# A change to a kernel

A Trainium2 kernel in raw Bass. Each change is traced through the code before it is run; then its result is given, and at the end why.

## The inputs

From the reference program:

~~~python
kernel_name = 'mk_adaln_d4_jaxref_r8_268b33'
~~~

The reference program's inputs, by name, type and shape:

~~~text
L0_attn_x: float32 [4, 1024, 128]
L0_attn_in_proj_w: float32 [128, 512]
L0_attn_conv_w: float32 [256, 4]
L0_attn_conv_b: float32 [256]
L0_attn_x_proj_w: float32 [256, 40]
L0_attn_dt_proj_w: float32 [8, 256]
L0_attn_dt_proj_b: float32 [256]
L0_attn_A_log: float32 [256, 16]
L0_attn_D_param: float32 [256]
L0_attn_out_proj_w: float32 [256, 128]
L0_ffn_controller: float32 [128, 16, 4]
L0_ffn_f1: float32 [128, 16, 4, 64]
L0_ffn_f2: float32 [16, 4, 64, 128]
L0_ffn_bias: float32 [16, 4, 64]
L0_c: float32 [4, 128]
L0_wmod: float32 [128, 768]
L1_attn_Wq: float32 [128, 128]
L1_attn_bq: float32 [128]
L1_attn_Wdown: float32 [128, 32]
L1_attn_bdown: float32 [32]
L1_attn_Wup: float32 [32, 256]
L1_attn_bup: float32 [256]
L1_attn_Wout: float32 [128, 128]
L1_attn_bout: float32 [128]
L1_ffn_Wg: float32 [16, 128]
L1_ffn_bg: float32 [16]
L1_ffn_Wgu: float32 [16, 128, 256]
L1_ffn_bgu: float32 [16, 256]
L1_ffn_Wd: float32 [16, 128, 128]
L1_ffn_bd: float32 [16, 128]
L1_c: float32 [4, 128]
L1_wmod: float32 [128, 768]
L2_attn_Wq: float32 [128, 128]
L2_attn_bq: float32 [128]
L2_attn_Wk: float32 [128, 128]
L2_attn_bk: float32 [128]
L2_attn_Wv: float32 [128, 128]
L2_attn_bv: float32 [128]
L2_attn_Wu: float32 [128, 128]
L2_attn_bu: float32 [128]
L2_attn_Wo: float32 [128, 128]
L2_attn_bo: float32 [128]
L2_attn_scale: float32 [128]
L2_ffn_gate_w: float32 [128, 8]
L2_ffn_w1: float32 [8, 128, 512]
L2_ffn_w2: float32 [8, 512, 128]
L2_c: float32 [4, 128]
L2_wmod: float32 [128, 768]
L3_attn_Wq: float32 [128, 128]
L3_attn_bq: float32 [128]
L3_attn_Wk: float32 [128, 128]
L3_attn_bk: float32 [128]
L3_attn_Wv: float32 [128, 128]
L3_attn_bv: float32 [128]
L3_attn_Wo: float32 [128, 128]
L3_attn_bo: float32 [128]
L3_ffn_ln_g: float32 [128]
L3_ffn_ln_b: float32 [128]
L3_ffn_Wr: float32 [128, 7]
L3_ffn_W1: float32 [7, 128, 512]
L3_ffn_W3: float32 [7, 128, 512]
L3_ffn_W2: float32 [7, 512, 128]
L3_ffn_W1s: float32 [128, 512]
L3_ffn_W3s: float32 [128, 512]
L3_ffn_W2s: float32 [512, 128]
L3_c: float32 [4, 128]
L3_wmod: float32 [128, 768]
~~~

## The kernel

This version passes the check below. Parts that the changes do not touch are left out, as marked.

~~~python
from contextlib import ExitStack
import concourse.bass as bass
from concourse import mybir
from concourse.alu_op_type import AluOpType as ALU
import numpy as np
F32 = mybir.dt.float32
BF16 = mybir.dt.bfloat16
U32 = mybir.dt.uint32
I32 = mybir.dt.int32
ACT = mybir.ActivationFunctionType
AX = mybir.AxisListType
P = 128
BATCH = 4
SEQ = 1024
TOK = BATCH * SEQ
TILE = 512
NT = TOK // TILE
TPB = SEQ // TILE
KT = TOK // P
# ... lines 20 to 22 left out
SA, CA, GA, SB, CB, GB = range(6)
# ... lines 24 to 30 left out
class Chain:
    def __init__(self, eng, sem, per_turn=0, turn=0):
        self.eng, self.sem, self.base, self.n = eng, sem, turn * per_turn, 0
        self.per_turn = per_turn
    def __call__(self, ins):
        self.wait(self.add(ins))
    def add(self, ins):
        self.n += 1
        ins.then_inc(self.sem, 1)
        return self.n
    def wait(self, n):
        self.eng.wait_ge(self.sem, self.base + n)
class Core:
    def __init__(self, nc, ctx, ins):
# ... lines 45 to 47 left out
        def sb(name, shape, dt=F32):
            return ctx.enter_context(nc.sbuf_tensor(name, shape, dt))
# ... lines 50 to 52 left out
        self.mean_w = sb("mean_w", [P, P])
        self.center = sb("center", [P, P])
        self.ident = sb("ident", [P, P])
# ... lines 56 to 63 left out
        self.back = nc.dram_tensor("slots_back", (slots, P), F32, kind="Internal").ap()
# ... lines 65 to 70 left out
        self.ln = {n: ctx.enter_context(nc.semaphore("ln_" + n))
                   for n in ("cent", "sq", "var", "logv", "rstd", "xn", "h")}
def vec(c, name):
    k = VECS.index(name)
    return c.vecs[:, k:k + 1]
def stage_setup(c):
    nc, ins = c.nc, c.ins
    with ExitStack() as s:
# ... lines 79 to 84 left out
        ps = s.enter_context(nc.psum_tensor("mod_ps", [P, LAYERS, 6, BATCH], F32))
# ... lines 86 to 163 left out
def stage_norm(c, src, dst, scale, shift, sync=None, pool_=None):
    nc, base, call = c.nc, c.ln_calls * NT, c.ln_calls
    c.ln_calls += 1
    ln = c.ln
    with ExitStack() as s:
        sq = s.enter_context(nc.sbuf_tensor(f"ln_sq{call}", [P, 2, TILE], F32))
        lv = s.enter_context(nc.sbuf_tensor(f"ln_lv{call}", [P, 4, TILE], F32))
        xn = s.enter_context(nc.sbuf_tensor(f"ln_xn{call}", [P, 2, TILE], F32))
        eps = s.enter_context(nc.sbuf_tensor(f"ln_eps{call}", [P, 1], F32))
# ... lines 173 to 245 left out
LIMIT, ALPHA = 7.0, 1.702
def stage_dispatch(c, tag, experts, index, gates, token, prefetch, of_block=None, logits_bias=False, capacity=None,
# ... lines 248 to 251 left out
    PAIRS = 2 * KT
# ... lines 253 to 255 left out
    both = [P, 2, KT, E]
    full = [P, KT, E]
    small = [P, KT]
    with ExitStack() as s:
        def sb(name, shape, dt=F32):
            return s.enter_context(nc.sbuf_tensor(f"{tag}_{name}", shape, dt))
# ... lines 262 to 272 left out
        gate = sb("gate", [P, 2, KT])
# ... lines 274 to 294 left out
        with nc.Block() as block:
# ... lines 296 to 338 left out
            def _(act):
# ... lines 340 to 347 left out
                for k, ch in enumerate(BY_ACT):
# ... lines 349 to 353 left out
                    for g in range(ch * CH, (ch + 1) * CH):
                        last = nc.scalar.activation(hot_high[:, g, :], hot_high[:, g, :], ACT.Relu,
                                                    bias=number[:, g:g + 1], scale=number_by_block[:, g:g + 1])
# ... lines 357 to 366 left out
            def _(dve):
# ... lines 368 to 374 left out
                tt, ts, stt = nc.vector.tensor_tensor, nc.vector.tensor_scalar, nc.vector.scalar_tensor_tensor
# ... lines 376 to 452 left out
def stage_combine(c, tag, layer, index, gates, back):
    nc = c.nc
    with ExitStack() as s:
# ... lines 456 to 458 left out
        both = s.enter_context(nc.sbuf_tensor(f"{tag}_both", [P, KT, P], F32))
        first_ready, sum_ready, sum_turned, x_ready = (
            s.enter_context(nc.semaphore(f"{tag}_{n}")) for n in ("first_ready", "sum_ready", "sum_turned", "x_ready"))
        before = 16 * 8 * c.mixtures
        c.mixtures += 1
        with nc.Block() as block:
# ... lines 465 to 472 left out
            def _(dve):
                tt, ts, stt = nc.vector.tensor_tensor, nc.vector.tensor_scalar, nc.vector.scalar_tensor_tensor
# ... lines 475 to 505 left out
def stage_moe2(c):
# ... lines 507 to 510 left out
    with ExitStack() as s:
        def sb(name, shape, dt=F32):
            return s.enter_context(nc.sbuf_tensor(f"{tag}_{name}", shape, dt))
# ... lines 514 to 523 left out
        with ExitStack() as s2, nc.Block() as block:
# ... lines 525 to 531 left out
            x_turned, xt_ready, w1_ready, w2_ready, h_mm, g_ready, o_mm, out_ready = (sem(n) for n in (
                "x_turned", "xt_ready", "w1_ready", "w2_ready", "h_mm", "g_ready", "o_mm", "out_ready"))
            before = list(c.fetches)
# ... lines 535 to 647 left out
def stage_moe1(c):
# ... lines 649 to 652 left out
    with ExitStack() as s:
        def sb(name, shape, dt=F32):
            return s.enter_context(nc.sbuf_tensor(f"{tag}_{name}", shape, dt))
# ... lines 656 to 660 left out
        BIAS = E * 3 * P
        bias, part, rest = sb("bias", [P, BIAS // P]), sb("part", [P, 3, BIAS // P], BF16), sb("rest", [P, 2, BIAS // P])
# ... lines 663 to 673 left out
        with ExitStack() as s2, nc.Block() as block:
# ... lines 675 to 682 left out
            gate, sig, up, glu, g = (sb2(n, [P, 2, U, P]) for n in ("gate", "sig", "up", "glu", "g"))
# ... lines 684 to 687 left out
            before = list(c.fetches)
# ... lines 689 to 776 left out
            def _(act):
# ... lines 778 to 782 left out
                def sigmoid(i):
                    act.wait_ge(gate_ready, i + 1)
                    nc.scalar.activation(sig[:, i % 2, :, :], gate[:, i % 2, :, :], ACT.Sigmoid,
                                         scale=ALPHA).then_inc(sig_ready, 1)
# ... lines 787 to 802 left out
            def _(dve):
                tt, ts, stt = nc.vector.tensor_tensor, nc.vector.tensor_scalar, nc.vector.scalar_tensor_tensor
# ... lines 805 to 847 left out
def stage_moe3(c, out):
# ... lines 849 to 854 left out
    with ExitStack() as s:
        def sb(name, shape, dt=F32):
            return s.enter_context(nc.sbuf_tensor(f"m3_{name}", shape, dt))
# ... lines 858 to 867 left out
        with ExitStack() as s2, nc.Block() as block:
# ... lines 869 to 881 left out
            before = list(c.fetches)
# ... lines 883 to 1021 left out
            def _(dve):
                tt, ts, stt = nc.vector.tensor_tensor, nc.vector.tensor_scalar, nc.vector.scalar_tensor_tensor
# ... lines 1024 to 1053 left out
                def add_to_x(t):
                    dve.wait_ge(sum_mm, t + 1)
                    at = slice(t * TILE, (t + 1) * TILE)
                    stt(c.x_t[:, at], o_ps[:, t % 2, :], c.mod[:, 3, GB, t:t + 1], c.x_t[:, at], ALU.mult,
                        ALU.add).then_inc(x_ready, 1)
# ... lines 1059 to 1064 left out
                done(stt(empty[:, :], token[:, :], -1.0, empty[:, :], ALU.add, ALU.add))
                done(nc.vector.tensor_copy(to_i[:, :], empty[:, :]))
                done(ts(from_i[:, :], to_i[:, :], TOK - 1, None, ALU.bitwise_and))
# ... lines 1068 to 1094 left out
def stage_head_attention(c):
# ... lines 1096 to 1098 left out
    with ExitStack() as s:
        def sb(name, shape, dt=F32):
            return s.enter_context(nc.sbuf_tensor(f"h1_{name}", shape, dt))
# ... lines 1102 to 1107 left out
        wdown, wo = sb("wdown", [P, 32]), sb("wo", [P, P])
# ... lines 1109 to 1117 left out
        (loaded, set_, lat_mm, lat_ready, qkv_mm, qkv_ready, pool1, share1, red1, max_done, s_ready, e_ready, pool2,
         share2, den_done, rden_done, red2, on_ready, turned, y_ready, o_mm, x_ready) = (sem(n) for n in (
             "loaded", "set", "lat_mm", "lat_ready", "qkv_mm", "qkv_ready", "pool1", "share1", "red1", "max_done",
             "s_ready", "e_ready", "pool2", "share2", "den_done", "rden_done", "red2", "on_ready", "turned", "y_ready",
             "o_mm", "x_ready"))
        def scores_of(n):
            return sc_ps[:, n % 2, 0:HEADS * HEADS].rearrange("p (h g) -> p h g", g=HEADS)
        def product1(eng, q, n, h0, h1):
# ... lines 1126 to 1128 left out
            return eng.tensor_tensor(pr1[:, n % 2, h0:h1, :, :], q.unsqueeze(2).to_broadcast(shape),
                                     k.unsqueeze(1).to_broadcast(shape), ALU.mult)
        def product2(eng, v, n, h0, h1):
            shape = [P, h1 - h0, HD, HEADS]
            return eng.tensor_tensor(pr2[:, n % 2, h0:h1, :, :], e[:, n % 2, h0:h1, :].unsqueeze(2).to_broadcast(shape),
                                     v.unsqueeze(1).to_broadcast(shape), ALU.mult)
        with nc.Block() as block:
            @block.sync
            def _(sp):
                for dst, name in ((wq[:, :], "h1_wq"), (wkv[:, :, :], "h1_wkv"), (bq[:, :], "h1_bq"),
                                  (bout[:, :], "h1_bout"), (wdown[:, :], "h1_wdown"), (wo[:, :], "h1_wo")):
                    sp.dma_start(dst, ins[name]).then_inc(loaded, 16)
            @block.tensor
            def _(pe):
# ... lines 1143 to 1147 left out
                def project(n):
                    u, j = divmod(n, NQ)
                    if j == 0:
                        pe.wait_ge(lat_ready, u + 1)
                    if n >= 2:
                        pe.wait_ge(share2, n - 1)
                    ps, here = qkv_ps[:, n % 2, :, :], lat[:, u % 2, j * P:(j + 1) * P]
                    nc.tensor.matmul(ps[:, 0, :], c.h_t[:, n * P:(n + 1) * P], wq[:, :], start=True, stop=False,
                                     skip_group_check=True)
                    nc.tensor.matmul(ps[:, 0, :], one[:, 0:P], bq[:, :], start=False, stop=True, skip_group_check=True)
                    nc.tensor.matmul(ps[:, 1:3, :], here, wkv[:, :, :], start=False, stop=True,
                                     skip_group_check=True).then_inc(qkv_mm, 1)
                def turn_back(n):
                    u, j = divmod(n, NQ)
                    pe.wait_ge(on_ready, n + 1)
                    if j == 0 and u:
                        pe.wait_ge(y_ready, u)
                    nc.tensor.transpose(y_ps[:, j * P:(j + 1) * P], on[:, n % 2, :], c.ident[:, :]).then_inc(turned, 1)
                def out(u):
                    pe.wait_ge(y_ready, u + 1)
                    if u:
                        pe.wait_ge(x_ready, u)
                    nc.tensor.matmul(o_ps[:, :], wo[:, :], y[:, u % 2, :], start=True, stop=False)
                    nc.tensor.matmul(o_ps[:, :], bout[:, :], one[:, :], start=False, stop=True).then_inc(o_mm, 1)
# ... lines 1172 to 1174 left out
                project(0)
                project(1)
                for n in range(KT + 1):
# ... lines 1178 to 1181 left out
                    if n + 2 < KT:
                        project(n + 2)
# ... lines 1184 to 1186 left out
            def _(act):
                def latent(u):
# ... lines 1189 to 1191 left out
                    nc.scalar.activation(lat[0:32, u % 2, :], lat_ps[0:32, :], ACT.Identity,
                                         bias=vec(c, "L1_bdown")[0:32, :]).then_inc(lat_ready, 1)
                def copy(n):
                    act.wait_ge(qkv_mm, n + 1)
                    if n >= 3:
                        act.wait_ge(pool2, n - 2)
                        act.wait_ge(share1, n - 2)
                    nc.scalar.copy(qk[:, n % 3, :, :], qkv_ps[:, n % 2, 0:2, :])
                    nc.scalar.copy(vd[:, n % 3, :, :],
                                   qkv_ps[:, n % 2, 2, :].rearrange("p (g d) -> p d g", d=HD)).then_inc(qkv_ready, 1)
                def exponential(n):
# ... lines 1203 to 1207 left out
                    nc.scalar.activation(e[:, n % 2, :, :], scores_of(n), ACT.Exp, scale=SOFTMAX_SCALE).then_inc(e_ready, 1)
                def gather(u):
                    act.wait_ge(turned, NQ * (u + 1))
                    if u >= 2:
                        act.wait_ge(o_mm, u - 1)
                    nc.scalar.copy(y[:, u % 2, :], y_ps[:, :]).then_inc(y_ready, 1)
                nc.scalar.preload_act_table(ACT.Exp)
                act.wait_ge(set_, 2)
                latent(0)
                copy(0)
                copy(1)
                for n in range(KT + 1):
# ... lines 1220 to 1223 left out
                    if n + 2 < KT:
                        copy(n + 2)
# ... lines 1226 to 1245 left out
            def _(dve):
# ... lines 1247 to 1263 left out
                def shift(n):
                    dve.wait_ge(max_done, n + 1)
                    tt(scores_of(n), scores_of(n), mx[:, :].unsqueeze(2).to_broadcast([P, HEADS, HEADS]),
                       ALU.subtract).then_inc(s_ready, 1)
                def denominators(n):
                    nc.vector.reduce_sum(den[:, :], e[:, n % 2, :, :], AX.X).then_inc(den_done, 1)
                    dve.wait_ge(den_done, n + 1)
                    nc.vector.reciprocal(rden[:, n % 2, :], den[:, :]).then_inc(rden_done, 1)
# ... lines 1272 to 1276 left out
                def scale(n):
# ... lines 1278 to 1281 left out
                    tt(on[:, n % 2, :].rearrange("p (h d) -> p h d", d=HD),
                       sum_ps[:, 0:P].rearrange("p (h d) -> p h d", d=HD),
                       rden[:, n % 2, :].unsqueeze(2).to_broadcast([P, HEADS, HD]), ALU.mult).then_inc(on_ready, 1)
                def add(u):
                    dve.wait_ge(o_mm, u + 1)
                    at = slice(u * TILE, (u + 1) * TILE)
                    nc.vector.scalar_tensor_tensor(c.x_t[:, at], o_ps[:, :], c.mod[:, 1, GA, u:u + 1], c.x_t[:, at],
                                                   ALU.mult, ALU.add).then_inc(x_ready, 1)
# ... lines 1290 to 1292 left out
                for n in range(KT + 1):
# ... lines 1294 to 1299 left out
                    if n:
                        reduce2(n - 1)
                        scale(n - 1)
# ... lines 1303 to 1317 left out
def stage_linear_attention(c):
    nc, ins = c.nc, c.ins
    HEADS_PAIRS = 4
    PAIRS = 2 * NT
    D = 16
    with ExitStack() as s:
        def sb(name, shape, dt=F32):
            return s.enter_context(nc.sbuf_tensor(f"a2_{name}", shape, dt))
# ... lines 1326 to 1329 left out
        w, wo, tri = sb("w", [P, 4, P]), sb("wo", [P, P]), sb("tri", [P, P])
# ... lines 1331 to 1333 left out
        def weights(sp):
            for dst, name in ((w[:, :, :], "a2_w"), (wo[:, :], "a2_wo"), (tri[:, :], "a2_tri"),
                              (parity[:, :], "a2_parity"), (bmask[:, :], "a2_bmask")):
                sp.dma_start(dst, ins[name]).then_inc(loaded, 16)
            sp.dma_start(bv[:, :], ins["a2_bv"].to_broadcast([P, P])).then_inc(loaded, 16)
# ... lines 1339 to 1341 left out
            pool.wait_ge(v_zero, 1)
        adaln(c, 2, SA, CA, weights, zeros)
        ut, vb = sb("ut", [P, TOK]), sb("vb", [P, 2, TILE])
        e = sb("e", [P, 2, TILE])
# ... lines 1346 to 1370 stand in the diff
        def bank(kind, t):
            return pj[:, turn[kind, t] % 2, :]
        with nc.Block() as block:
            @block.tensor
            def _(pe):
                def claim(kind, t):
                    n = turn[kind, t]
                    if n < 2:
                        return
# ... lines 1380 to 1393 stand in the diff
                    for j in range(4):
                        mm = nc.tensor.matmul(en_ps[:, 2 * (t % 2), j * P:(j + 1) * P],
                                              c.h_t[:, (4 * t + j) * P:(4 * t + j + 1) * P], w[:, 0, :], start=True, stop=True)
                    mm.then_inc(S["early_mm"], 1)
                def gate(t):
                    if t >= 2:
                        pe.wait_ge(S["u_ready"], t - 1)
                    nc.tensor.matmul(en_ps[:, 2 * (t % 2) + 1, :], w[:, 1, :], c.h_t[:, at(t)], start=True,
                                     stop=True).then_inc(S["early_mm"], 1)
                def query_key(t, x):
                    kind = "qk"[x]
                    claim(kind, t)
                    nc.tensor.matmul(bank(kind, t), w[:, 2 + x, :], c.h_t[:, at(t)], start=True,
                                     stop=True).then_inc(S["qk_mm"], 1)
                def keys_turned(t):
                    claim("kt", t)
                    pe.wait_ge(S["elu_ready"], 2 * t + 2)
                    for j in range(4):
                        mm = nc.tensor.transpose(bank("kt", t)[:, j * P:(j + 1) * P], k[:, t % 2, j * P:(j + 1) * P],
                                                 c.ident[:, :])
                    mm.then_inc(S["k_turned"], 1)
                def keys_values(t):
                    claim("kv", t)
                    pe.wait_ge(S["kn_ready"], t + 1)
                    pe.wait_ge(S["v_ready"], t + 1)
                    for j in range(4):
                        mm = nc.tensor.matmul(bank("kv", t)[:, j * P:(j + 1) * P], kn[:, t % 2, j, :],
                                              vz[:, 4 * t + j, :, 0::2, :], start=True, stop=True)
                    mm.then_inc(S["kv_mm"], 1)
                def energies(t, pair):
# ... lines 1424 to 1427 left out
                    if n == 0:
                        pe.wait_ge(S["vb_ready"], NT)
                        pe.wait_ge(S["u_ready"], NT)
# ... lines 1431 to 1436 left out
                            mm = nc.tensor.matmul(en_ps[:, g, 2 * i * P:(2 * i + 2) * P], k[rows, t % 2, j * P:(j + 1) * P],
                                                  qz[rows, t % 2, :, j * P:(j + 1) * P], start=True, stop=True)
                            if i:
                                mm.then_inc(S["en_mm"], 1)
# ... lines 1441 to 1447 stand in the diff
                    for i in range(2):
                        j = 2 * pair + i
                        first = t % TPB == 0 and j == 0
                        to = out_ps[:, t % 2, j * P:(j + 1) * P]
                        if not first:
                            state = kv[:, t % 2, j - 1, :] if j else kv[:, (t - 1) % 2, 3, :]
                            nc.tensor.matmul(to, state, q[:, t % 2, j * P:(j + 1) * P], start=True, stop=False,
                                             skip_group_check=True)
                        for h in range(2):
                            for g in range(HEADS_PAIRS):
                                own = vz[:, 4 * t + j, g, h:h + 2, :].rearrange("p x d -> p (x d)")
                                mm = nc.tensor.matmul(to[32 * g:32 * g + 32, :], own, en[:, pair, g, i, h, :],
# ... lines 1460 to 1472 stand in the diff
                    value(t)
                    gate(t)
                    if t == 2:
# ... lines 1476 to 1499 stand in the diff
                def exp(t, x):
                    n = 2 * t + x
                    act.wait_ge(S["qk_mm"], n + 1)
                    if t:
                        act.wait_ge(S["elu_ready"], n - 1)
                    nc.scalar.activation(e[:, x, :], bank("qk"[x], t), ACT.Exp,
                                         bias=vec(c, ("L2_bq", "L2_bk")[x])).then_inc(S["exp_done"], 1)
# ... lines 1507 to 1511 left out
                def silu_u(t):
                    act.wait_ge(S["early_mm"], 2 * t + 2)
                    nc.scalar.activation(ut[:, at(t)], en_ps[:, 2 * (t % 2) + 1, :], ACT.Silu,
                                         bias=vec(c, "L2_bu")).then_inc(S["u_ready"], 1)
                def keys_to_tokens(t):
                    act.wait_ge(S["k_turned"], t + 1)
                    if t >= 2:
                        act.wait_ge(S["kv_mm"], t - 1)
                    nc.scalar.copy(kn[:, t % 2, :, :].rearrange("p j d -> p (j d)"), bank("kt", t)).then_inc(S["kn_ready"], 1)
# ... lines 1521 to 1546 stand in the diff
                nc.scalar.preload_act_table(ACT.Silu)
                for t in range(NT):
                    silu_v(t)
                    silu_u(t)
# ... lines 1551 to 1569 stand in the diff
                def split(t):
                    pool.wait_ge(S["elu_ready"], 2 * t + 1)
                    if t >= 2:
                        pool.wait_ge(S["en_mm"], 8 * (t - 1))
                    shape = [P, 2, TILE]
                    tt(qz[:, t % 2, :, :], q[:, t % 2, :].unsqueeze(1).to_broadcast(shape),
                       parity[:, :].unsqueeze(2).to_broadcast(shape), ALU.mult).then_inc(S["qz_ready"], 1)
                def sums(t):
                    pool.wait_ge(S["kvm_ready"], t + 1)
                    for j in range(4):
                        before = kv[:, t % 2, j - 1, :] if j else kv[:, (t - 1) % 2, 3, :]
                        if j == 0 and t % TPB == 0:
                            continue
                        n = j - 1 + (t % TPB) + sum(3 + u % TPB for u in range(t))
                        if n:
                            pool.wait_ge(steps, n)
# ... lines 1586 to 1608 stand in the diff
            @block.vector
            def _(dve):
                tt, ts, stt = nc.vector.tensor_tensor, nc.vector.tensor_scalar, nc.vector.scalar_tensor_tensor
                def biased(t):
# ... lines 1613 to 1615 left out
                    tt(vb[:, t % 2, :].rearrange("p (j d) -> p j d", j=4),
                       en_ps[:, 2 * (t % 2), :].rearrange("p (j d) -> p j d", j=4),
                       bv[:, :].unsqueeze(1).to_broadcast([P, 4, P]), ALU.add).then_inc(S["vb_ready"], 1)
                def elu(t, x):
                    n = 2 * t + x
                    dve.wait_ge(S["exp_done"], n + 1)
                    ts(e[:, x, :], e[:, x, :], 1.0, -1.0, ALU.min, ALU.add).then_inc(S["t_ready"], 1)
                    dve.wait_ge(S["t_ready"], n + 1)
                    if t >= 2:
                        dve.wait_ge(S["en_mm"], 8 * (t - 1))
                        dve.wait_ge(S["out_mm"], 2 * (t - 1))
                    stt((q, k)[x][:, t % 2, :], bank("qk"[x], t), vec(c, ("L2_bq", "L2_bk")[x]), e[:, x, :], ALU.add,
                        ALU.max).then_inc(S["elu_ready"], 1)
                def mask(t, pair):
                    n = 2 * t + pair
                    if n >= 2:
                        dve.wait_ge(S["out_mm"], n - 1)
                    for g in range(HEADS_PAIRS):
                        dve.wait_ge(S["en_mm"], 4 * n + g + 1)
                        tt(en[:, pair, g, :, :, :].rearrange("p i h q -> p (i h) q"),
                           en_ps[:, g, :].rearrange("p (x q) -> p x q", q=P),
                           tri[:, :].unsqueeze(1).to_broadcast([P, 4, P]), ALU.mult).then_inc(S["en_ready"], 1)
                def own_heads(t):
                    dve.wait_ge(S["kv_mm"], t + 1)
                    if t >= 2:
                        dve.wait_ge(S["kv_sum"], t)
# ... lines 1642 to 1655 stand in the diff
                for t in range(NT):
# ... lines 1657 to 1674 stand in the diff
    d["a2_tri"] = np.triu(np.ones((P, P), np.float32))
    head = np.arange(P) // 16
    d["a2_parity"] = (head[:, None] % 2 == np.arange(2)[None]).astype(np.float32)
    d["a2_bmask"] = (head[:, None] == head[None]).astype(np.float32)
# ... lines 1679 to 1684 left out
def load_piece(sp, q_parts, k_parts, g, n, q9, k9, done):
    rows = slice(g * HD, (g + 1) * HD)
    a = n // 2
    at = slice(a * 3 * HD, (a + 1) * 3 * HD)
    if n % 2 == 0:
        q = q_parts[rows, a, :, :, :].rearrange("d u h t -> d (u h t)")
        sp.dma_start(q9[at, :, :, :].rearrange("p u h t -> p (u h t)"),
                     q.unsqueeze(1).to_broadcast([HD, 3, HG * SEQ])).then_inc(done, 16)
# ... lines 1693 to 1697 left out
def stage_window_attention(c):
# ... lines 1699 to 1705 left out
    with ExitStack() as s:
        def sb(name, shape, dt=F32):
            return s.enter_context(nc.sbuf_tensor(f"L3a_{name}", shape, dt))
# ... lines 1709 to 1741 left out
        c0 = sb("c0", [P, 1])
# ... lines 1743 to 1745 left out
        def bank(job):
            k = first_jobs.index(job) % 3 if job in first_jobs else 0
            return st_ps[:, k - 1, :] if k else pj[:, :]
        (acc_set, c0_mm, c0_set, qk_mm, f_ready, hi, r1_ready, mid, r2_ready, lo, v_mm,
         va_ready, mx_mm, mx_done, neg_turned, neg_chain, neg_parts, st_ready, exp_done, pv_done, acc_out,
         rec_chain, rec_ready, y_ready, o_mm, z_ready, x_ready) = (sem(n) for n in (
             "acc_set", "c0_mm", "c0_set", "qk_mm", "f_ready", "hi", "r1_ready",
             "mid", "r2_ready", "lo", "v_mm", "va_ready", "mx_mm", "mx_done", "neg_turned", "neg_chain", "neg_parts",
             "st_ready", "exp_done", "pv_done", "acc_out", "rec_chain", "rec_ready", "y_ready", "o_mm",
             "z_ready", "x_ready"))
# ... lines 1756 to 1763 left out
        with nc.Block() as block:
            @block.sync
            def _(sp):
# ... lines 1767 to 1791 left out
                def load_weighed(n):
                    b, u = n // 2, n % 2
                    sp.wait_ge(stored[u], 16 * HG * (b + 1))
                    if b:
                        sp.wait_ge(y_ready, n - 1)
# ... lines 1797 to 1826 left out
            def _(pool):
# ... lines 1828 to 1835 left out
                def divided(n):
                    pool.wait_ge(rec_ready, n + 1)
                    if n:
                        pool.wait_ge(o_mm, n)
                    nc.gpsimd.tensor_tensor(y[:, :], od[:, n % 2, 0, :], od[:, n % 2, 1, :], ALU.mult).then_inc(y_ready, 1)
                def added(n):
                    at = slice(n * TILE, (n + 1) * TILE)
                    pool.wait_ge(z_ready, n + 1)
                    nc.gpsimd.tensor_tensor(c.x_t[:, at], c.x_t[:, at], z[:, n % 2, :], ALU.add).then_inc(x_ready, 1)
# ... lines 1845 to 1863 left out
                pool.wait_ge(x_ready, 2 * BATCH)
            @block.tensor
            def _(pe):
                issued = {"qk": 0, "v": 0, "o": 0}
                def pj_free(kind):
                    for reader, before in ((f_ready, "qk"), (va_ready, "v"), (z_ready, "o")):
                        if issued[before]:
                            pe.wait_ge(reader, issued[before])
                    issued[kind] += 1
                def bank_free(kind, i):
# ... lines 1874 to 1878 left out
                    if k >= 3:
                        before, j = first_jobs[k - 3]
                        pe.wait_ge(f_ready if before == "qk" else va_ready, j + 1)
                def project(i):
                    b, u, x = i // 4, i // 2 % 2, i % 2
                    at = (b * TPB + u) * TILE
                    bank_free("qk", i)
                    nc.tensor.matmul(bank(("qk", i)), w[:, x, :], c.h_t[:, at:at + TILE], start=True,
                                     stop=True).then_inc(qk_mm, 1)
                def values(n):
                    b, shift, u = n // 4, n // 2 % 2 == 0, n % 2
                    bank_free("v", n)
                    to = bank(("v", n))
# ... lines 1892 to 1898 left out
                def out(n):
                    pj_free("o")
                    pe.wait_ge(y_ready, n + 1)
                    nc.tensor.matmul(pj[:, :], w[:, 3, :], y[:, :], start=True, stop=True).then_inc(o_mm, 1)
# ... lines 1903 to 1922 left out
                def turn(j):
# ... lines 1924 to 1926 left out
                    nc.tensor.transpose(tr_ps[0:16, :], neg[:, j % 2, :, :].rearrange("p h q -> p (h q)"),
                                        c.ident[:, :]).then_inc(neg_turned, 1)
# ... lines 1929 to 1961 left out
                nc.tensor.matmul(tr_ps[:, 0:1], w[:, 3, :], vec(c, "L3_bv"), start=True, stop=True).then_inc(c0_mm, 1)
# ... lines 1963 to 1997 left out
            def _(act):
# ... lines 1999 to 2021 left out
                def reciprocal(n):
                    act.wait_ge(od_in[n % 2], 32 * (n // 2 + 1))
                    den = od[:, n % 2, 1, :]
                    nc.scalar.activation(den, den, ACT.Ln).then_inc(rec_chain, 1)
                    act.wait_ge(rec_chain, n + 1)
                    nc.scalar.activation(den, den, ACT.Exp, scale=-1.0).then_inc(rec_ready, 1)
# ... lines 2028 to 2056 left out
            def _(dve):
# ... lines 2058 to 2098 left out
                def gated(n):
                    dve.wait_ge(o_mm, n + 1)
                    if n >= 2:
                        dve.wait_ge(x_ready, n - 1)
                    nc.vector.tensor_scalar(z[:, n % 2, :], pj[:, :], c0[:, :], c.mod[:, 3, GA, n:n + 1], ALU.add,
                                            ALU.mult).then_inc(z_ready, 1)
# ... lines 2105 to 2143 left out
def stage_mamba(c):
    nc, ins = c.nc, c.ins
    NS, TAPS = 16, 4
# ... lines 2147 to 2149 left out
    with ExitStack() as s:
        def sb(name, shape, dt=F32):
            return s.enter_context(nc.sbuf_tensor(f"ma_{name}", shape, dt))
# ... lines 2153 to 2163 left out
        xc, sq = sb("xc", [P, 2, TILE]), sb("sq", [P, 2, TILE])
# ... lines 2165 to 2180 left out
        S = {n: sem(n) for n in names}
        uses = [("xc", 1, 0), ("xc", 1, 1)]
# ... lines 2183 to 2203 left out
        with nc.Block() as block:
# ... lines 2205 to 2228 left out
            def _(pe):
# ... lines 2230 to 2245 left out
                def gate(b, i, ps):
                    t, h = divmod(i, 2)
                    return nc.tensor.matmul(ps, w_in[:, 2 + h, :], c.h_t[:, tile(b, t)], start=True, stop=True)
# ... lines 2249 to 2263 left out
                def claim(kind, b, i):
                    if turn[kind, b, i]:
                        pe.wait_ge(S["in_free"], turn[kind, b, i])
# ... lines 2267 to 2352 left out
            def _(act):
# ... lines 2354 to 2362 left out
                def scaled(b, t):
                    act.wait_ge(S["xn_ready"], b * 2 + t + 1)
                    k = b * TPB + t
                    nc.scalar.activation(c.h_t[:, tile(b, t)], xc[:, t, :], ACT.Identity, bias=c.mod[:, 0, SA, k:k + 1],
                                         scale=c.mod[:, 0, CA, k:k + 1]).then_inc(S["h_ready"], 1)
# ... lines 2368 to 2372 left out
                def high_part(b, src):
# ... lines 2374 to 2380 left out
                    nc.scalar.activation(part[:, :], src[0:ROWS, :], ACT.Identity,
                                         scale=minus[:, k:k + 1]).then_inc(S["part_ready"], 1)
                def steps(b, i, ps, freed):
                    h, t = divmod(i, 2)
                    bias = vec(c, f"dt_b{h}")
# ... lines 2386 to 2392 left out
                def decay(b, j):
# ... lines 2394 to 2396 left out
                    for late in range(2):
# ... lines 2398 to 2400 left out
                        mm = nc.scalar.activation(da_of(n)[:, t, :], dt[:, b % 2, h, part_of(t)], ACT.Exp,
                                                  scale=a[:, j % NS, h:h + 1])
# ... lines 2403 to 2405 left out
                def first_batch():
# ... lines 2407 to 2421 left out
                    for i, ps in enumerate((da_ps[:, 0, :], da_ps[:, 1, :], da_ps[:, 2, :], in_ps[:, :])):
                        t, h = divmod(i, 2)
                        act.wait_ge(S["early_mm"], i + 5)
                        nc.scalar.activation(u[:, 0, h, part_of(t)], ps, ACT.Silu,
                                             bias=vec(c, f"conv_b{h}")).then_inc(freed, 1)
# ... lines 2427 to 2445 left out
                def ahead(b, j):
# ... lines 2447 to 2452 left out
                    if j in (7, 9, 11, 13):
# ... lines 2454 to 2458 left out
                        nc.scalar.activation(conv[:, h, part_of(t)], in_ps[:, :], ACT.Identity,
                                             bias=vec(c, f"conv_b{h}")).then_inc(freed, 1)
# ... lines 2461 to 2504 left out
            def _(pool):
                tt = nc.gpsimd.tensor_tensor
                def normed(b, t):
                    pool.wait_ge(S["rstd_ready"], b * 2 + t + 1)
                    tt(xc[:, t, :], xc[:, t, :], rstd[:, t, :], ALU.mult).then_inc(S["xn_ready"], 1)
# ... lines 2510 to 2564 left out
            def _(dve):
                tt, ts, stt = nc.vector.tensor_tensor, nc.vector.tensor_scalar, nc.vector.scalar_tensor_tensor
# ... lines 2567 to 2590 left out
                def add(b, t):
                    dve.wait_ge(S["in_mm"], turn["out", b, t] + 1)
                    k = b * TPB + t
                    stt(c.x_t[:, tile(b, t)], in_ps[:, :], c.mod[:, 0, GA, k:k + 1], c.x_t[:, tile(b, t)], ALU.mult,
                        ALU.add).then_inc(S["in_free"], 1)
# ... lines 2596 to 2632 left out
def stage_slots(c):
    nc, ins = c.nc, c.ins
    G = 16
    SLOTS = P // 2
    GROUPS = TOK // G
    GPT = P // G
    PAIRS = SLOTS // 2
    F = P // 2
    with ExitStack() as s:
        def sb(name, shape, dt=F32):
            return s.enter_context(nc.sbuf_tensor(f"f0_{name}", shape, dt))
# ... lines 2644 to 2647 left out
        f1, f2, bias = sb("f1", [P, SLOTS, F]), sb("f2", [P, PAIRS, P]), sb("bias", [P, PAIRS])
# ... lines 2649 to 2654 left out
        S = {n: sem(n) for n in names}
# ... lines 2656 to 2929 left out
~~~

## The check

Each version is built for the chip and then run in the instruction-level simulator with its race detector on. The run must end, and the outputs must be finite and agree with the reference within bounds. A version can fail by a data race, a semaphore race, a deadlock, NaN or inf, wrong values, a read of memory that it has not written, or a refusal by the build. The simulator fills memory that was never written with NaN and refuses most reads of bytes that still belong to an earlier tile.

## Change 1, to the kernel above

~~~diff
--- before.py
+++ after.py
@@ -1346,25 +1346,28 @@
         q, k, qz = sb("q", [P, 2, TILE]), sb("k", [P, 2, TILE]), sb("qz", [P, 2, 2, TILE])
         kn, kv = sb("kn", [P, 2, 4, P]), sb("kv", [P, 2, 4, P])
         en = sb("en", [P, 2, HEADS_PAIRS, 2, 2, P])
-        sq, rms, inv = sb("sq", [P, TILE]), sb("rms", [P, TILE]), sb("inv", [P, 2, TILE])
-        y, z = sb("y", [P, 2, TILE]), sb("z", [P, 2, TILE])
-        tiny, small, c0 = sb("tiny", [P, 1]), sb("small", [P, 1]), sb("c0", [P, NT])
+        sq, y, zt, z = sb("sq", [P, TILE]), sb("y", [P, TILE]), sb("zt", [P, TILE]), sb("z", [P, 2, TILE])
+        ln, root, iroot = sb("ln", [P, 4]), sb("root", [P, 4]), sb("iroot", [P, 4])
+        rms, diag = sb("rms", [P, 4]), sb("diag", [P, 4, P])
+        tiny, c0 = sb("tiny", [P, 1]), sb("c0", [P, NT])
         en_ps, out_ps, pj = psum("en_ps", [P, HEADS_PAIRS, TILE]), psum("out_ps", [P, 2, TILE]), psum("pj", [P, 2, TILE])
         names = ("set", "early_mm", "vb_ready", "v_ready", "u_ready", "qk_mm", "exp_done", "t_ready", "elu_ready",
                  "qz_ready", "k_turned", "kn_ready", "kv_mm", "kvm_ready", "kv_sum", "en_mm", "en_ready", "out_mm",
-                 "sq_ready", "mean_mm", "ln_done", "rms_ready", "ln_rms", "inv_ready", "y0_ready", "y_ready", "o_mm",
-                 "z_ready", "x_ready")
+                 "sq_ready", "ms_mm", "ln_done", "root_ready", "iroot_ready", "rms_chain", "diag_ready",
+                 "y_ready", "o_mm", "zt_ready", "back_mm", "z_ready", "x_ready")
         S = {n: sem(n) for n in names}
         uses = [("q", 0), ("k", 0), ("kt", 0), ("kv", 0)]
-        for t in range(NT + 2):
+        for t in range(NT + 1):
             if t + 1 < NT:
                 uses += [("q", t + 1), ("k", t + 1)]
-            if 2 <= t:
-                uses += [("wo", t - 2)]
-            if 1 <= t <= NT:
-                uses += [("mean", t - 1)]
+            if t:
+                uses += [("ms", t - 1), ("wo", t - 1)]
             if t + 1 < NT:
-                uses += [("kt", t + 1), ("kv", t + 1)]
+                uses += [("kt", t + 1)]
+            if t:
+                uses += [("back", t - 1)]
+            if t + 1 < NT:
+                uses += [("kv", t + 1)]
         turn = {use: n for n, use in enumerate(uses)}
         def at(t):
             return slice(t * TILE, (t + 1) * TILE)
@@ -1380,14 +1383,11 @@
                     before, u = uses[n - 2]
                     if before in "qk":
                         pe.wait_ge(S["elu_ready"], 2 * u + (1 if before == "q" else 2))
-                    elif before == "kt":
-                        pe.wait_ge(S["kn_ready"], u + 1)
-                    elif before == "kv":
-                        pe.wait_ge(S["kvm_ready"], u + 1)
-                    elif before == "mean":
-                        pe.wait_ge(S["ln_done"], u + 1)
+                    elif before == "ms":
+                        pe.wait_ge(S["rms_chain"], 4 * u + 1)
                     else:
-                        pe.wait_ge(S["z_ready"], u + 1)
+                        pe.wait_ge(S[{"kt": "kn_ready", "kv": "kvm_ready", "wo": "zt_ready", "back": "z_ready"}[before]],
+                                   u + 1)
                 def value(t):
                     if t >= 2:
                         pe.wait_ge(S["vb_ready"], t - 1)
@@ -1441,7 +1441,8 @@
                 def output(t, pair):
                     n = 2 * t + pair
                     if pair == 0 and t >= 2:
-                        pe.wait_ge(S["y0_ready"], t - 1)
+                        pe.wait_ge(S["y_ready"], t - 1)
+                        pe.wait_ge(S["sq_ready"], t - 1)
                     pe.wait_ge(S["en_ready"], 4 * n + 4)
                     if pair == 0:
                         pe.wait_ge(S["kv_sum"], t + 1)
@@ -1460,13 +1461,27 @@
                                                       start=first and h == 0, stop=h == 1, skip_group_check=True)
                     mm.then_inc(S["out_mm"], 1)
                 def mean(t):
-                    claim("mean", t)
+                    claim("ms", t)
                     pe.wait_ge(S["sq_ready"], t + 1)
-                    nc.tensor.matmul(bank("mean", t), c.mean_w[:, :], sq[:, :], start=True, stop=True).then_inc(S["mean_mm"], 1)
+                    for j in range(4):
+                        mm = nc.tensor.matmul(bank("ms", t)[:, j:j + 1], sq[:, j * P:(j + 1) * P], c.mean_w[:, 0:1],
+                                              start=True, stop=True)
+                    mm.then_inc(S["ms_mm"], 1)
                 def project(t):
                     claim("wo", t)
                     pe.wait_ge(S["y_ready"], t + 1)
-                    nc.tensor.matmul(bank("wo", t), wo[:, :], y[:, t % 2, :], start=True, stop=True).then_inc(S["o_mm"], 1)
+                    for j in range(4):
+                        mm = nc.tensor.matmul(bank("wo", t)[:, j * P:(j + 1) * P], y[:, j * P:(j + 1) * P], wo[:, :],
+                                              start=True, stop=True)
+                    mm.then_inc(S["o_mm"], 1)
+                def turned_back(t):
+                    claim("back", t)
+                    pe.wait_ge(S["zt_ready"], t + 1)
+                    pe.wait_ge(S["diag_ready"], t + 1)
+                    for j in range(4):
+                        mm = nc.tensor.matmul(bank("back", t)[:, j * P:(j + 1) * P], zt[:, j * P:(j + 1) * P],
+                                              diag[:, j, :], start=True, stop=True)
+                    mm.then_inc(S["back_mm"], 1)
                 query_key(0, 0)
                 query_key(0, 1)
                 for t in range(NT):
@@ -1476,24 +1491,25 @@
                         keys_turned(0)
                     if t == 4:
                         keys_values(0)
-                for t in range(NT + 2):
+                for t in range(NT + 1):
                     if t < NT:
                         energies(t, 0)
-                    if 1 <= t <= NT:
+                    if t:
                         output(t - 1, 1)
                     if t + 1 < NT:
                         query_key(t + 1, 0)
                         query_key(t + 1, 1)
-                    if 2 <= t:
-                        project(t - 2)
+                    if t:
+                        mean(t - 1)
+                        project(t - 1)
                     if t < NT:
                         energies(t, 1)
-                    if 1 <= t <= NT:
-                        mean(t - 1)
-                    if t < NT:
                         output(t, 0)
                     if t + 1 < NT:
                         keys_turned(t + 1)
+                    if t:
+                        turned_back(t - 1)
+                    if t + 1 < NT:
                         keys_values(t + 1)
             @block.scalar
             def _(act):
@@ -1521,26 +1537,26 @@
                 def square(t):
                     act.wait_ge(S["out_mm"], 2 * t + 2)
                     if t:
-                        act.wait_ge(S["mean_mm"], t)
+                        act.wait_ge(S["ms_mm"], t)
                     nc.scalar.activation(sq[:, :], out_ps[:, t % 2, :], ACT.Square).then_inc(S["sq_ready"], 1)
-                def inverse(t):
-                    act.wait_ge(S["mean_mm"], t + 1)
+                def roots(t):
+                    act.wait_ge(S["ms_mm"], t + 1)
                     if t:
-                        act.wait_ge(S["ln_rms"], t)
-                    nc.scalar.activation(rms[:, :], bank("mean", t), ACT.Ln, bias=tiny[:, 0:1]).then_inc(S["ln_done"], 1)
+                        act.wait_ge(S["rms_chain"], 4 * t)
+                    nc.scalar.activation(ln[:, :], bank("ms", t)[:, 0:4], ACT.Ln, bias=tiny[:, 0:1]).then_inc(S["ln_done"], 1)
                     act.wait_ge(S["ln_done"], t + 1)
-                    nc.scalar.activation(rms[:, :], rms[:, :], ACT.Exp, scale=0.5).then_inc(S["rms_ready"], 1)
-                    act.wait_ge(S["rms_ready"], t + 1)
-                    if t >= 2:
-                        act.wait_ge(S["y0_ready"], t - 1)
-                    nc.scalar.activation(inv[:, t % 2, :], rms[:, :], ACT.Ln, bias=small[:, 0:1]).then_inc(S["ln_rms"], 1)
-                    act.wait_ge(S["ln_rms"], t + 1)
-                    nc.scalar.activation(inv[:, t % 2, :], inv[:, t % 2, :], ACT.Exp, scale=-1.0).then_inc(S["inv_ready"], 1)
+                    nc.scalar.activation(iroot[:, :], ln[:, :], ACT.Exp, scale=-0.5).then_inc(S["iroot_ready"], 1)
+                    nc.scalar.activation(root[:, :], ln[:, :], ACT.Exp, scale=0.5).then_inc(S["root_ready"], 1)
+                def projected(t):
+                    act.wait_ge(S["o_mm"], t + 1)
+                    if t:
+                        act.wait_ge(S["back_mm"], t)
+                    nc.scalar.copy(zt[:, :], bank("wo", t)).then_inc(S["zt_ready"], 1)
                 def gated(t):
-                    act.wait_ge(S["o_mm"], t + 1)
+                    act.wait_ge(S["back_mm"], t + 1)
                     if t >= 2:
                         act.wait_ge(S["x_ready"], t - 1)
-                    nc.scalar.activation(z[:, t % 2, :], bank("wo", t), ACT.Identity, bias=c0[:, t:t + 1],
+                    nc.scalar.activation(z[:, t % 2, :], bank("back", t), ACT.Identity, bias=c0[:, t:t + 1],
                                          scale=c.mod[:, 2, GA, t:t + 1]).then_inc(S["z_ready"], 1)
                 exp(0, 0)
                 exp(0, 1)
@@ -1551,19 +1567,20 @@
                     if t == 2:
                         keys_to_tokens(0)
                 nc.scalar.preload_act_table_set(LN_EXP_SET)
-                act.wait_ge(S["set"], 3)
-                for t in range(NT + 2):
-                    if 1 <= t <= NT:
+                act.wait_ge(S["set"], 2)
+                for t in range(NT + 1):
+                    if t:
                         square(t - 1)
                     if t + 1 < NT:
                         exp(t + 1, 0)
                         exp(t + 1, 1)
-                    if 2 <= t:
-                        gated(t - 2)
-                    if 1 <= t <= NT:
-                        inverse(t - 1)
+                    if t:
+                        roots(t - 1)
+                        projected(t - 1)
                     if t + 1 < NT:
                         keys_to_tokens(t + 1)
+                    if t:
+                        gated(t - 1)
             @block.gpsimd
             def _(pool):
                 tt = nc.gpsimd.tensor_tensor
@@ -1586,23 +1603,25 @@
                         last = tt(kv[:, t % 2, j, :], kv[:, t % 2, j, :], before, ALU.add).then_inc(steps, 1)
                     pool.wait_ge(steps, n + 1)
                     pool.sem_inc(S["kv_sum"], 1)
-                def gate(t):
-                    pool.wait_ge(S["y0_ready"], t + 1)
-                    tt(y[:, t % 2, :], y[:, t % 2, :], ut[:, at(t)], ALU.mult).then_inc(S["y_ready"], 1)
+                def diagonals(t):
+                    pool.wait_ge(S["rms_chain"], 4 * t + 4)
+                    if t:
+                        pool.wait_ge(S["back_mm"], t)
+                    shape = [P, 4, P]
+                    tt(diag[:, :, :], c.ident[:, :].unsqueeze(1).to_broadcast(shape),
+                       rms[:, :].unsqueeze(2).to_broadcast(shape), ALU.mult).then_inc(S["diag_ready"], 1)
                 def add(t):
                     pool.wait_ge(S["z_ready"], t + 1)
                     tt(c.x_t[:, at(t)], c.x_t[:, at(t)], z[:, t % 2, :], ALU.add).then_inc(S["x_ready"], 1)
                 steps = sem("kv_steps")
                 split(0)
                 sums(0)
-                pool.wait_ge(S["u_ready"], NT)
-                for t in range(NT + 2):
-                    if 2 <= t:
-                        gate(t - 2)
+                for t in range(NT + 1):
                     if t + 1 < NT:
                         split(t + 1)
-                    if 2 <= t:
-                        add(t - 2)
+                    if t:
+                        diagonals(t - 1)
+                        add(t - 1)
                     if t + 1 < NT:
                         sums(t + 1)
                 pool.wait_ge(S["x_ready"], NT)
@@ -1642,14 +1661,24 @@
                         dve.wait_ge(S["out_mm"], 2 * t - 1)
                     tt(kv[:, t % 2, :, :], bank("kv", t).rearrange("p (j d) -> p j d", j=4),
                        bmask[:, :].unsqueeze(1).to_broadcast([P, 4, P]), ALU.mult).then_inc(S["kvm_ready"], 1)
-                def normed(t):
-                    dve.wait_ge(S["inv_ready"], t + 1)
-                    if t >= 2:
-                        dve.wait_ge(S["o_mm"], t - 1)
-                    stt(y[:, t % 2, :], out_ps[:, t % 2, :], vec(c, "L2_scale"), inv[:, t % 2, :], ALU.mult,
-                        ALU.mult).then_inc(S["y0_ready"], 1)
+                def gated(t):
+                    dve.wait_ge(S["sq_ready"], t + 1)
+                    dve.wait_ge(S["u_ready"], t + 1)
+                    if t:
+                        dve.wait_ge(S["o_mm"], t)
+                    stt(y[:, :], out_ps[:, t % 2, :], vec(c, "L2_scale"), ut[:, at(t)], ALU.mult,
+                        ALU.mult).then_inc(S["y_ready"], 1)
+                def inverse(t):
+                    chain = Chain(dve, S["rms_chain"], 4, t)
+                    dve.wait_ge(S["iroot_ready"], t + 1)
+                    if t:
+                        dve.wait_ge(S["diag_ready"], t)
+                    chain(tt(rms[:, :], bank("ms", t)[:, 0:4], iroot[:, :], ALU.mult))
+                    dve.wait_ge(S["root_ready"], t + 1)
+                    chain(tt(rms[:, :], rms[:, :], root[:, :], ALU.add))
+                    chain(ts(rms[:, :], rms[:, :], 0.5, 1e-8, ALU.mult, ALU.add))
+                    chain(nc.vector.reciprocal(rms[:, :], rms[:, :]))
                 nc.vector.memset(tiny[:, :], 1e-30).then_inc(S["set"], 1)
-                nc.vector.memset(small[:, :], 1e-8).then_inc(S["set"], 1)
                 ts(c0[:, :], c.mod[:, 2, GA, :], vec(c, "L2_bo"), None, ALU.mult).then_inc(S["set"], 1)
                 elu(0, 0)
                 elu(0, 1)
@@ -1657,18 +1686,20 @@
                     biased(t)
                     if t == 5:
                         own_heads(0)
-                for t in range(NT + 2):
+                for t in range(NT + 1):
                     if t < NT:
                         mask(t, 0)
+                    if t:
+                        gated(t - 1)
                     if t + 1 < NT:
                         elu(t + 1, 0)
                         elu(t + 1, 1)
+                    if t:
+                        inverse(t - 1)
                     if t < NT:
                         mask(t, 1)
                     if t + 1 < NT:
                         own_heads(t + 1)
-                    if 1 <= t <= NT:
-                        normed(t - 1)
 def layout_linear_attention(a, d, bf):
     d["a2_w"] = np.stack([a[f"L2_attn_W{n}"].T for n in "vuqk"], 1)
     d["a2_wo"] = a["L2_attn_Wo"].T
~~~

### Trace

1. Hunks in order.
- Buffers: `rms`, `inv`, `small` and the two-slot `y` go. `ln`, `root`, `iroot`, `rms` become [P, 4]; `diag` is [P, 4, P]; `y`, `zt` have one slot. The semaphore list and `uses` (turns of the two `pj` banks) change.
- `claim`: new reader table for `ms`, `wo`, `back`.
- PE: `output` waits on `y_ready` and `sq_ready`; `mean`, `project` work token-major; `turned_back` is new; the loop is reordered and runs NT+1 trips.
- ACT: `roots`, `projected`, `gated`; the set count becomes 2.
- Pool: `gate` is removed, `diagonals` added.
- DVE: `gated` and `inverse` replace `normed`.

2. Does `uses` match the PE's program order?
- The list gives q0 0, k0 1, kt0 2, kv0 3, q1 4, k1 5, kt1 6, kv1 7, q2 8, k2 9, ms0 10, wo0 11, kt2 12, back0 13, kv2 14, q3 15, k3 16, ms1 17, wo1 18, kt3 19, back1 20, kv3 21.
- PE trip 1 issues query_key(2), mean(0), project(0), keys_turned(2), turned_back(0), keys_values(2): the same order.
- Trip 6 ends at kv7 = 49. Trip 7 is ms6 50, wo6 51, back6 52; trip 8 is ms7 53, wo7 54, back7 55. PE skips the q/k/kt/kv calls there too, so turns and program agree.

3. Does each claim wait for every reader of turn n-2?
- kt2 (12) follows ms0: `rms_chain` >= 1. The bank is read by ACT's Ln and by `chain(tt(rms, bank("ms", t)...` on DVE. That DVE op waits `iroot_ready`, and ACT issues iroot only after `ln_done`. One increment therefore covers both readers, and ACT and DVE never read the bank together.
- back0 (13) follows wo0: `zt_ready` >= 1, from its only reader. q3 (15) follows back0: `z_ready` >= 1. ms1 (17) follows q3: `elu_ready` >= 7, after exp and elu. ms6 (50) follows back5: `z_ready` >= 6. wo6 (51) follows kv7: `kvm_ready` >= 8. ms7 (53) follows wo6: `zt_ready` >= 7. wo7 (54) follows back6: `z_ready` >= 7. back7 (55) follows ms6's successor in its bank, ms7 (53): `rms_chain` >= 29. Each threshold is u+1 or 4u+1 as needed.

4. Is `out_ps` safe with two readers? ACT squares bank t%2 after `out_mm` 2t+2. DVE `gated` waits `sq_ready` >= t+1, so the reads are serial. The next write of that bank, output(t+2, 0), waits for `y_ready` and `sq_ready` >= t+1. The Trainium skill's PSUM page makes any two engines on one bank and quadrant a collision; here all are separated.

5. Single-slot buffers, write after read.
- `sq`: square(t) waits `ms_mm` >= t, so mean(t-1) has read it.
- `y`: gated(t) waits `o_mm` >= t. `zt`: projected(t) waits `back_mm` >= t. `diag`: `back_mm` >= t on Pool.
- `rms`: inverse(t) waits `diag_ready` >= t before its first write. `ln`, `iroot`, `root`: roots(t) waits `rms_chain` >= 4t, and step 4 of the chain follows waits on both `iroot_ready` and `root_ready`, so all readers are past.
- `z` keeps two slots with `x_ready` >= t-1.

6. Read after write on one engine. The skill's VectorE page says DVE program order alone leaves stale data. `Chain(dve, S["rms_chain"], 4, t)` fits the signature (per_turn 4, turn t), base 4t, and each call waits for its own increment: 1 to 4 at t=0, 29 to 32 at t=7. On ACT, `ln_done` is waited before both Exps. Pool waits 4t+4 before reading `rms`. These thresholds admit only the intended increments, those of `rms_chain` all from one DVE stream.

7. Removed waits. Pool's `u_ready` >= NT guarded `ut` for `gate`; `ut` is now read on DVE, under `dve.wait_ge(S["u_ready"], t + 1)`. `small` is gone together with its memset, so `set` has two printed increments left, tiny and c0; ACT waits for 2.

8. Can the engines lock? Middle trip t=3.
- PE: energies(3,0), output(2,1), q4 (z_ready 2, gated(1) on ACT's trip 2), k4 (kvm_ready 4), mean(2) (elu_ready 9, sq_ready 3), project(2) (elu_ready 10, y_ready 3).
- ACT: square(2) needs out_mm 6, already issued; then exp(4), roots(2), projected(2).
- DVE: mask(3,0), gated(2) (sq_ready 3, o_mm 2), elu(4), inverse(2), then mask(3,1). elu(4) needs out_mm 6 and en_mm 24, both issued before q4.
- PE energies(3,1) needs only mask(3,0)'s side; output(3,0) needs kv_sum 4, from Pool's trip 2. keys_turned(4) needs rms_chain 9, from inverse(2), whose ms_mm was issued earlier. turned_back(2) needs zt_ready 3 and diag_ready 3; Pool's split(4) and diagonals(2) depend on work already reached. keys_values(4) then releases own_heads(4), which also has out_mm 7 from output(3,0). ACT does keys_to_tokens(4) before gated(2), matching kt before back.

No wait points forward. Omitted lines of `energies` are unchanged.

9. First and last trips. t=0: q1 needs kn_ready 1, k1 needs kvm_ready 1; both come from the prologue. t=8: PE has output(7,1), mean(7), project(7), turned_back(7). ACT gated(6) ends its trip 7, so z_ready 7 arrives for wo7. DVE does gated(7), inverse(7); Pool diagonals(7), add(7). All counts reach NT.

10. Values.
- `mean`: lhsT is sq [features, 128 tokens], rhs `mean_w[:, 0:1]`, output [tokens, 1]: the token's mean, given the uniform columns that the old broadcast use needed; the initialiser is left out.
- `project` gives y.T @ wo, the transpose of the old result. `turned_back` gives zt.T @ diag = [out, token] times the token's factor. The factor commutes with scale, u and wo, and bias `c0` is added afterwards, as before.
- The factor is 1/(0.5(ms/root + root) + 1e-8), a Newton step on the same root. With ms = 0, 0 times 1e15 stays 0, so nothing is infinite.

11. Legality. N = 1 fp32 matmul stands elsewhere (`tr_ps[:, 0:1]`). Four start=True matmuls into disjoint columns of one bank clear bits, not data, and none accumulates further. `diagonals` touches only SBUF on Pool. `stt` has one PSUM tensor. Banks remain 4+2+2 = 8. SBUF falls by about 4 KiB per partition. Semaphores go from 29 to 31 here; the total cannot be formed.

12. Weighing. No fault came out of the printed lines. The riskiest new access is DVE's second read of the `ms` bank, closed by `pe.wait_ge(S["rms_chain"], 4 * u + 1)` in `claim`. The forecast is that the version passes, the remaining doubt being in omitted lines and rounding.

Verdict before the run: it passes the check (chance of passing: 89 in 100).

### Result

The version passed the check. It also gave the right result on a Trainium2 chip.

## Why change 1 passed

A near version failed with a data race:

~~~text
PsumBankConflict: PSUM bank conflict (core 0): DVE READ(a2_out_ps) and the earlier Activation READ(a2_out_ps) both use PSUM bank 4, partitions 0-31, and nothing orders them: the earlier instruction is Activation instruction #850 and engine DVE is only synchronized with Activation instructions through #849.
Prior Instruction I-13045 : ACT Activation wait:S[a2_out_mm]>=2 out=[dt.float32@a2_sq_set:[[512, 128], [1, 512]]] in=[dt.float32@a2_out_ps_set:[[1024, 128], [1, 512]], 0, 1, 0] func=ActivationFunctionType.Square  update:S[a2_sq_ready]++1
[cut]
~~~

From that version to this one:

~~~diff
--- before.py
+++ after.py
@@ -1663,5 +1663,5 @@
                        bmask[:, :].unsqueeze(1).to_broadcast([P, 4, P]), ALU.mult).then_inc(S["kvm_ready"], 1)
                 def gated(t):
-                    dve.wait_ge(S["out_mm"], 2 * t + 2)
+                    dve.wait_ge(S["sq_ready"], t + 1)
                     dve.wait_ge(S["u_ready"], t + 1)
                     if t:
~~~

Token-major normalisation lets DVE's `gated` read `out_ps` early. In the old kernel `normed` waited `inv_ready`, which ACT raised only after its Square of the same tile, so the two reads were serial. Now y = `out_ps` × `L2_scale` × `ut` does not need the square's value, and that data dependence is gone.

Both readers become ready on the same event: `square(t)` waits `out_mm` >= 2t+2, and so did the near version's `gated(t)`. Its message shows t=0: the Square with `S[a2_out_mm]>=2`, updating `a2_sq_ready`, against a DVE read of `a2_out_ps`, both in bank 4. DVE was synchronised with Activation only through #849, one short of #850. The DVE instruction is not printed; from the lines that differ it is likely the `stt` of `gated(0)`.

`dve.wait_ge(S["sq_ready"], t + 1)` puts the DVE read after the Square completes. Since the Square itself waited `out_mm`, the matmul is covered as well. The deciding rule is in the message and in the Trainium skill's PSUM page: two engines may not use one bank and quadrant at once, read against read included. By that page the near version could raise `PSUM_COLLISION` and return wrong data; no chip run of it is shown.

The trace in hindsight. The forecast was right. Step 4 decided it: it paired the Square with DVE's `gated` on bank t%2 and closed the pair with `sq_ready` >= t+1, the very line the near version lacks.

Step 3 is false in its words "back7 (55) follows ms6's successor in its bank, ms7 (53)": ms6 has turn 50 and bank 0, ms7 has turn 53 and bank 1. The threshold 29 stands, since 4·7+1 = 29. Its closing words "Each threshold is u+1 or 4u+1 as needed" are false for `elu_ready`: the 7 it gives for ms1 after q3 is 2·3+1, as `claim` computes it.

Step 8's remark on `energies` and step 10's on uniform columns of `mean_w` rested on left-out lines; the pass shows no deadlock and right values in the simulated run, though not those lines themselves. Step 12 named the `ms` bank as the riskiest access, while the near run shows `out_ps`.

To carry over. When a rewrite frees a second engine from a value that used to order it behind another reader of the same PSUM bank, check that a semaphore from that reader still separates the two reads. A shared wait on the producing matmul does not.
